# A change to a kernel

A Trainium2 kernel in raw Bass. Each change is traced through the code before it is run; then its result is given, and at the end why.

## The inputs

From the reference program:

~~~python
kernel_name = 'mk_decoder_postln_d1_seqx_r4_1e8efe'
~~~

The reference program's inputs, by name, type and shape:

~~~text
x: float32 [16, 112, 1024]
ctx_4096: float32 [16, 375, 1024]
L0_attn_w_gate: float32 [2752, 1024]
L0_attn_w_up: float32 [2752, 1024]
L0_attn_w_down: float32 [1024, 2752]
L0_xattn_Wq: float32 [1024, 1024]
L0_xattn_Wk: float32 [1024, 256]
L0_xattn_Wv: float32 [1024, 256]
L0_xattn_Wo: float32 [1024, 1024]
L0_ffn_qweight: int32 [1024, 128]
L0_ffn_qscale: float32 [8, 1024]
L0_ffn_qzeros: int32 [8, 1024]
~~~

## The kernel

This version passes the check below. Parts that the changes do not touch are left out, as marked.

~~~python
from contextlib import ExitStack
import concourse.bass as bass
from concourse import mybir
F32 = mybir.dt.float32
F32R = mybir.dt.float32r
BF16 = mybir.dt.bfloat16
I32 = mybir.dt.int32
I16 = mybir.dt.int16
ALU = mybir.AluOpType
ACT = mybir.ActivationFunctionType
AX_X = mybir.AxisListType.X
P = 128
B, S, D = 16, 112, 1024
C = 375
CP = C + 1
I = 2752
KD = D // P
MI = (I + P - 1) // P
MI_FULL = I // P
TAIL = I - MI_FULL * P
ZEROED = I // 2
G, GB = 4, 4
T = GB * S
H, KV, HD = 32, 8, 32
REP = H // KV
KT = 3
KN = C // KT
VW = 3 * HD
SCALE = float(HD) ** -0.5
EPS = 1e-5
QG = 128
NQ = D // QG
class Bufs:
    def __init__(self, nc, ctx, tag):
        self.nc, self.ctx, self.tag = nc, ctx, tag
    def sb(self, name, shape, dt):
        return self.ctx.enter_context(self.nc.sbuf_tensor(f"{self.tag}_{name}", shape, dt))
    def ps(self, name, shape, dt):
        return self.ctx.enter_context(self.nc.psum_tensor(f"{self.tag}_{name}", shape, dt))
    def sem(self, name):
        return self.ctx.enter_context(self.nc.semaphore(f"{self.tag}_{name}"))
def matmul3(nc, out, wh, wl, xh, xl, first, last):
    nc.tensor.matmul(out, wh, xh, start=first, stop=False)
    nc.tensor.matmul(out, wh, xl, start=False, stop=False)
    return nc.tensor.matmul(out, wl, xh, start=False, stop=last)
# ... lines 46 to 59 left out
        def _(sp):
            sp.dma_start(packed[:], q_weight.rearrange("(o p) c -> p o c", p=P)).then_inc(loaded, 16)
            sp.dma_start(scale[:], q_scale).then_inc(loaded, 16)
            sp.dma_start(zero_i[:], q_zero).then_inc(loaded, 16)
            sp.wait_ge(copied, KD)
            sp.dma_start(w3_dram, w_io[:]).then_inc(stored, 16)
            sp.wait_ge(stored, 16)
# ... lines 67 to 82 left out
        def _(pe):
            for k in range(KD):
                if k == 0:
                    pe.wait_ge(unpacked, KD)
                if k >= 2:
                    pe.wait_ge(copied, k - 1)
                for o in range(KD):
                    last = nc.tensor.transpose(pt[k % 2][:, o, :], w_oi[:, o, k * P:(k + 1) * P], ident_b[:])
                last.then_inc(tr, 1)
        @block.scalar
        def _(act):
            for k in range(KD):
                act.wait_ge(tr, k + 1)
                nc.scalar.copy(w_io[:, k, :], pt[k % 2][:].rearrange("p o c -> p (o c)")).then_inc(copied, 1)
def context_pass(nc, ctx_t, w_kv, kd, vd):
    KVD = KV * HD
    NB = 5
    with ExitStack() as ctx:
# ... lines 101 to 116 left out
        PAIRS = B // 2
        @block.sync
        def _(sp):
            def load(n, p):
                sp.wait_ge(lo_done, n + 1)
                sp.dma_start(c_raw[p][:, :, 0:C], ctx_t[n]).then_inc(loaded[p], 16)
            def store(n, p):
                sp.wait_ge(evac, NB * (n + 2))
                sp.dma_start(kd[n], k_out[p][:].bitcast(F32).rearrange("p m h c -> p (m h c)")).then_inc(stored[p], 16)
                sp.dma_start(vd[n], v_out[p][:].rearrange("p t v w -> p (t v w)")).then_inc(stored[p], 16)
# ... lines 127 to 142 left out
        def _(act):
            act.wait_ge(w_loaded, 16)
            nc.scalar.copy(w_hi[:], w_raw[:]).then_inc(w_hi_done, 1)
            with act.Fori(0, PAIRS) as i:
                for p in range(2):
                    act.wait_ge(loaded[p], 16 * i + 16)
                    act.wait_ge(used, 2 * i + p + 1)
                    nc.scalar.copy(c_hi[p][:], c_raw[p][:]).then_inc(hi_done, 1)
        @block.gpsimd
        def _(pool):
            pool.sem_inc(lo_done, 2)
            for p in range(2):
                nc.gpsimd.memset(c_raw[p][:, :, C:CP], 0.0).then_inc(pads, 1)
                nc.gpsimd.memset(v_out[p][:, :, :, HD:VW], 1.0).then_inc(pads, 1)
            pool.wait_ge(w_hi_done, 1)
            nc.gpsimd.tensor_tensor(w_lo[:], w_raw[:], w_hi[:].bitcast(F32), ALU.subtract).then_inc(w_split, 1)
            with pool.Fori(0, PAIRS) as i:
                for p in range(2):
                    pool.wait_ge(hi_done, 2 * i + p + 1)
                    nc.gpsimd.tensor_tensor(c_lo[p][:], c_raw[p][:], c_hi[p][:].bitcast(F32),
                                            ALU.subtract).then_inc(lo_done, 1)
# ... lines 164 to 202 left out
class Selection:
    AIM = ZEROED + 3.5
    GAINS = (1.0, 1.0, 0.7, 0.5, 0.4, 0.25)
    MEDIAN = 0.7526
    DENSITY = 1903.0
    SAMPLE = 512
    def __init__(self, nc, dve, m, keys, keep, scratch):
        self.nc, self.dve, self.keys, self.keep, self.scratch = nc, dve, keys, keep, scratch
        f = lambda name, shape, dt=F32: m.sb("sel_" + name, shape, dt)
        self.found, self.bit, self.trial, self.low = (f(n, [S, GB], I32) for n in ("found", "bit", "trial", "low"))
        self.left, self.count, self.bound, self.unit, self.off, self.off2, self.key = (
            f(n, [S, GB]) for n in ("left", "count", "bound", "unit", "off", "off2", "key"))
        self.top = f("top", [S, GB, 8])
        self.order = f("order", [S, 8])
        self.pick = f("pick", [S, GB, 8])
        self.bad = f("bad", [P, 32])
        self.bad_turned = f("bad_turned", [P, 32])
        self.bad_any = f("bad_any", [P, 1], I32)
    def start(self):
        nc = self.nc
        nc.vector.memset(self.bad[:], 0.0)
        for n in range(8):
            nc.vector.memset(self.order[:, n:n + 1], float(n))
        self.dve.drain()
    def count_keys(self, bound, op):
        for b in range(GB):
            self.nc.vector.tensor_scalar(self.keep[:, b, 0:I], self.keys[:, b, :], bound[:, b:b + 1], None,
                                         op, ALU.add, accum_out=self.count[:, b:b + 1])
        self.dve.drain()
# ... lines 232 to 271 left out
    def any_bad(self):
        return sum((self.dve.value_load(self.bad_any[q:q + 1, 0:1], min_val=0, max_val=1)
                    for q in range(32, P, 32)), self.dve.value_load(self.bad_any[0:1, 0:1], min_val=0, max_val=1))
# ... lines 275 to 308 left out
def gated_pass(nc, x_t, w_gu, w_d, w_d_tail, ident_f, ident_b, y_dram):
    DC = 3
    N_CH = 2 * MI + KD * DC
    RAW, SPL = 4, 2
    N_EV = 2 * MI + KD
    SPLIT_AT = {KD + 2: 2 * MI + 2, 2 * KD + 2: 2 * MI + 3}
    with ExitStack() as ctx:
# ... lines 316 to 329 left out
        with nc.sbuf_tensor("gp_act", [P, MI, T], F32) as act_t, nc.sbuf_tensor("gp_keys", [S, GB, I], F32) as keys:
            pass
        with nc.sbuf_tensor("gp_h_hi", [P, MI, T], F32R) as h_hi, nc.sbuf_tensor("gp_h_lo", [P, MI, T], F32R) as h_lo:
# ... lines 333 to 344 left out
        def rows(t):
            return P if t < MI_FULL else TAIL
        def tiles(c):
            return range(KD * c, min(KD * c + KD, MI))
        sums, upto = [0] * RAW, []
        for c in range(N_CH):
            sums[c % RAW] += 32 if c >= 2 * MI and (c - 2 * MI) % DC == DC - 1 else 16
            upto.append(sums[c % RAW])
        @block.sync
        def _(sp):
            def load_x(g):
                sp.wait_ge(x_lo_done, KD * g + 1)
                sp.dma_start(x_raw[:], x_t[g]).then_inc(x_loaded, 16)
            def store_y(g, j):
                sp.wait_ge(evac, N_EV * g + 2 * MI + j + 3)
                sp.dma_start(y_dram[g, j], y[j % 2][:]).then_inc(y_stored[j % 2], 16)
            for s in y_stored:
                sp.sem_inc(s, 1)
            with sp.Fori(0, G) as g:
                load_x(g)
                for c in range(N_CH):
                    slot, sem = raw[c % RAW], raw_loaded[c % RAW]
                    sp.wait_ge(lo_done, N_CH * g + c + 1)
                    if c < 2 * MI:
                        n = rows(c % MI)
                        sp.dma_start(slot[:, :, 0:n], w_gu[c // MI, :, :, (c % MI) * P:(c % MI) * P + n]
                                     if n < P else w_gu[c // MI, :, :, (c % MI) * P:(c % MI + 1) * P]).then_inc(sem, 16)
                    else:
                        j, cc = divmod(c - 2 * MI, DC)
                        full = [t for t in tiles(cc) if t < MI_FULL]
# ... lines 375 to 383 left out
        def part(t, c):
            if c < 2 * MI:
                return [t[:, :, 0:rows(c % MI)]]
            cc = (c - 2 * MI) % DC
            if cc < DC - 1:
                return [t[:, :, :]]
            n = len(tiles(cc)) - 1
            return [t[:, 0:n, :], t[0:TAIL, n, :]]
        @block.scalar
        def _(act):
            act.sem_inc(evac, 2)
            act.sem_inc(keyed, 2)
            with act.Fori(0, G) as g:
                def split_hi(c):
                    act.wait_ge(raw_loaded[c % RAW], sums[c % RAW] * g + upto[c])
                    act.wait_ge(used, N_CH * g + c + 1)
                    for o, i in zip(part(w_hi[c % SPL], c), part(raw[c % RAW], c)):
                        last = nc.scalar.copy(o, i)
                    last.then_inc(hi_done, 1)
                def make_keys(t):
                    n = rows(t)
                    act.wait_ge(turned, MI * g + t + 1)
                    nc.scalar.activation(keys[:, :, t * P:t * P + n], ptr[t % 2][:, :, 0:n],
                                         ACT.Abs).then_inc(keyed, 1)
                act.wait_ge(x_loaded, 16 * g + 16)
                act.wait_ge(used, N_CH * g + 2)
                for k in range(KD):
                    nc.scalar.copy(x_hi[:, k, :], x_raw[:, k, :]).then_inc(x_hi_done, 1)
                split_hi(0)
                split_hi(1)
                for c in range(MI):
                    n = rows(c)
                    act.wait_ge(used, N_CH * g + c + 3)
                    nc.scalar.activation(act_t[0:n, c, :], acc[c % 2][0:n, 0:T], ACT.Silu).then_inc(evac, 1)
                    split_hi(c + 2)
                    if c >= 1:
                        make_keys(c - 1)
                make_keys(MI - 1)
                for c in range(MI, 2 * MI):
# ... lines 423 to 425 left out
                    nc.scalar.copy(up[c % 2][0:n, :], acc[c % 2][0:n, 0:T]).then_inc(evac, 1)
                    split_hi(c + 2)
                for t in range(MI):
                    n = rows(t)
                    act.wait_ge(masked, MI * g + t + 3)
                    nc.scalar.copy(h_hi[0:n, t, :], h[t % 2][0:n, :]).then_inc(h_hi_done, 1)
                    if t in SPLIT_AT:
                        split_hi(SPLIT_AT[t])
                for j in range(KD):
                    for cc in range(DC):
                        c = 2 * MI + DC * j + cc
                        act.wait_ge(used, N_CH * g + c + 3)
                        if 2 * MI + 4 <= c + 2 < N_CH:
                            split_hi(c + 2)
                    act.wait_ge(y_stored[j % 2], 16 * (KD // 2) * g + 16 * (j // 2) + 1)
                    nc.scalar.copy(y[j % 2][:], acc[j % 2][:, 0:T]).then_inc(evac, 1)
# ... lines 442 to 452 left out
                def split_lo(c):
                    pool.wait_ge(hi_done, N_CH * g + c + 1)
                    for o, i, hi in zip(part(w_lo[c % SPL], c), part(raw[c % RAW], c), part(w_hi[c % SPL], c)):
                        last = nc.gpsimd.tensor_tensor(o, i, hi.bitcast(F32), ALU.subtract)
                    last.then_inc(lo_done, 1)
# ... lines 458 to 503 left out
                def turn(t):
                    pe.wait_ge(evac, N_EV * g + t + 3)
                    pe.wait_ge(keyed, MI * g + t + 1)
                    for b in range(GB):
                        last = nc.tensor.transpose(ptr[t % 2][:, b, :], act_t[:, t, b * S:(b + 1) * S], ident_f[:])
                    last.then_inc(turned, 1)
                def turn_mask(t):
                    pe.wait_ge(masked, MI * g + t + 1)
                    for b in range(GB):
                        last = nc.tensor.transpose(pmk[t % 2][:, b, :], keep[:, b, t * P:(t + 1) * P],
                                                   ident_b[0:S, 0:S])
                    last.then_inc(masks, 1)
# ... lines 516 to 529 left out
                for j in range(KD):
                    pe.wait_ge(evac, N_EV * g + 2 * MI + j + 1)
                    for cc in range(DC):
                        c = 2 * MI + DC * j + cc
                        pe.wait_ge(lo_done, N_CH * g + c + RAW + 1)
                        for t in tiles(cc):
                            n, s = rows(t), t - KD * cc
                            if j == 0:
                                if t + 2 < MI:
                                    turn_mask(t + 2)
                                pe.wait_ge(h_lo_done, MI * g + t + 3)
                            last = matmul3(nc, acc[j % 2][:, 0:T], w_hi[c % SPL][0:n, s, :], w_lo[c % SPL][0:n, s, :],
                                           h_hi[0:n, t, :], h_lo[0:n, t, :], t == 0, t == MI - 1)
                        last.then_inc(used, 1)
def layer_norm(nc, dve, src, stats, mv, var_eps, rstd, dst, ready, rooted, value):
    for n in range(2):
        nc.vector.bn_stats(stats[:, n, :], src[:, n * 512:(n + 1) * 512])
    dve.drain()
    nc.vector.bn_aggr(mv[:], stats[:].rearrange("p n s -> p (n s)"))
    dve.drain()
    nc.vector.tensor_scalar(var_eps[:], mv[:, 1:2], EPS, None, ALU.add).then_inc(ready, 1)
    dve.wait_ge(rooted, value)
    return nc.vector.tensor_scalar(dst, src, mv[:, 0:1], rstd[:, 0:1], ALU.subtract, ALU.mult)
def query_pass(nc, x_tok, y_dram, w_q, ident_f, y1_dram, qd):
    with ExitStack() as ctx:
        m = Bufs(nc, ctx, "qp")
        y_t = [m.sb(f"y_t{i}", [P, KD, T], F32) for i in range(1)]
        xs = m.sb("xs", [S, GB, D], F32)
        y1 = m.sb("y1", [S, GB, D], F32)
        y1_hi = m.sb("y1_hi", [P, KD, T], F32R)
        y1_lo = m.sb("y1_lo", [P, KD, T], F32R)
        wq_raw = m.sb("wq_raw", [P, KD, D], F32)
        wq_hi = m.sb("wq_hi", [P, KD, D], F32R)
        wq_lo = m.sb("wq_lo", [P, KD, D], F32R)
        q_out = [m.sb(f"q_out{i}", [P, 2, T], F32R) for i in range(2)]
        stats = m.sb("stats", [S, 2, 6], F32)
        mv = m.sb("mv", [S, 2], F32)
        var_eps = m.sb("var_eps", [S, 1], F32)
        rstd = m.sb("rstd", [S, 1], F32)
        neg_half = m.sb("neg_half", [S, 1], F32)
        p_tok = m.ps("p_tok", [S, D], F32)
        p_turn = [m.ps(f"p_turn{i}", [P, 4, P], F32) for i in range(2)]
        p_q = [m.ps(f"p_q{i}", [P, 512], F32) for i in range(2)]
        names = ("w_loaded", "w_hi_done", "w_split", "loaded", "tok", "added", "ready", "rooted", "normed",
                 "turned", "t_hi", "t_lo", "proj", "q_hi", "q_lo", "y1_stored", "half")
        (w_loaded, w_hi_done, w_split, loaded, tok, added, ready, rooted, normed,
         turned, t_hi, t_lo, proj, q_hi, q_lo, y1_stored, half) = (m.sem(n) for n in names)
        q_stored = [m.sem(f"q_stored{i}") for i in range(2)]
        block = ctx.enter_context(nc.Block())
        @block.sync
        def _(sp):
            for s in (y1_stored, *q_stored):
                sp.sem_inc(s, 1)
            sp.dma_start(wq_raw[:], w_q).then_inc(w_loaded, 16)
            with sp.Fori(0, G) as g:
                sp.wait_ge(added, GB * g + 1)
                sp.dma_start(y_t[0][:], y_dram[g].rearrange("k p t -> p k t")).then_inc(loaded, 16)
                sp.dma_start(xs[:], x_tok[g]).then_inc(loaded, 16)
                for b in range(GB):
                    sp.wait_ge(normed, GB * g + b + 1)
                    sp.dma_start(y1_dram[GB * g + b], y1[:, b, :]).then_inc(y1_stored, 16)
                for j in range(KV):
                    sp.wait_ge(q_lo, KV * g + j + 3)
                    for s in range(2):
                        sp.dma_start(qd[g, :, s].rearrange("b p m q -> p m b q")[:, j],
                                     q_out[j % 2][:, s, :].bitcast(F32).rearrange("p (b q) -> p b q", q=S)).then_inc(q_stored[j % 2], 16)
            sp.wait_ge(y1_stored, 16 * B + 1)
            for s in q_stored:
                sp.wait_ge(s, 16 * G * KV + 1)
        @block.gpsimd
        def _(pool):
            nc.gpsimd.memset(neg_half[:], -0.5).then_inc(half, 1)
            pool.wait_ge(w_hi_done, 1)
            nc.gpsimd.tensor_tensor(wq_lo[:], wq_raw[:], wq_hi[:].bitcast(F32), ALU.subtract).then_inc(w_split, 1)
            pool.wait_ge(half, 1)
            with pool.Fori(0, B) as n:
                pool.wait_ge(ready, n + 1)
                nc.gpsimd.tensor_tensor(rstd[:], var_eps[:], neg_half[:], ALU.pow).then_inc(rooted, 1)
        @block.scalar
        def _(act):
            act.wait_ge(w_loaded, 16)
            nc.scalar.copy(wq_hi[:], wq_raw[:]).then_inc(w_hi_done, 1)
            with act.Fori(0, G) as g:
                for b in range(GB):
                    for i in range(2):
                        act.wait_ge(turned, 2 * GB * g + 2 * b + i + 1)
                        if b == 0 and i == 0:
                            act.wait_ge(proj, KV * g + 1)
                        nc.scalar.copy(y1_hi[:, 4 * i:4 * i + 4, b * S:(b + 1) * S],
                                       p_turn[i][:, :, 0:S]).then_inc(t_hi, 1)
                for j in range(KV):
                    act.wait_ge(proj, KV * g + j + 2)
                    act.wait_ge(q_stored[j % 2], 16 * KV * g + 32 * (j // 2) + 1)
                    nc.scalar.copy(q_out[j % 2][:, 0, :], p_q[j % 2][:, 0:T]).then_inc(q_hi, 1)
        @block.vector
        def _(dve):
            dve.sem_inc(t_lo, 2)
            dve.sem_inc(q_lo, 2)
            dve.sem_inc(added, 1)
            with dve.Fori(0, G) as g:
                def lo_part(b):
                    for i in range(2):
                        dve.wait_ge(t_hi, 2 * GB * g + 2 * b + i + 1)
                        nc.vector.tensor_tensor(y1_lo[:, 4 * i:4 * i + 4, b * S:(b + 1) * S], p_turn[i][:, :, 0:S],
                                                y1_hi[:, 4 * i:4 * i + 4, b * S:(b + 1) * S].bitcast(F32),
                                                ALU.subtract).then_inc(t_lo, 1)
                dve.wait_ge(y1_stored, 16 * GB * g + 1)
                for b in range(GB):
                    dve.wait_ge(tok, GB * g + b + 1)
                    nc.vector.tensor_tensor(xs[:, b, :], xs[:, b, :], p_tok[:], ALU.add).then_inc(added, 1)
                    dve.drain()
                    layer_norm(nc, dve, xs[:, b, :], stats, mv, var_eps, rstd, y1[:, b, :], ready, rooted,
                               GB * g + b + 1).then_inc(normed, 1)
                    if b >= 1:
                        lo_part(b - 1)
                lo_part(GB - 1)
                for j in range(KV):
                    dve.wait_ge(q_hi, KV * g + j + 1)
                    nc.vector.tensor_tensor(q_out[j % 2][:, 1, :], p_q[j % 2][:, 0:T],
                                            q_out[j % 2][:, 0, :].bitcast(F32), ALU.subtract).then_inc(q_lo, 1)
        @block.tensor
        def _(pe):
            pe.sem_inc(proj, 1)
            pe.wait_ge(w_split, 1)
            with pe.Fori(0, G) as g:
                def to_tokens(b):
                    pe.wait_ge(added, GB * g + b + 1)
                    for k in range(KD):
                        last = nc.tensor.transpose(p_tok[:, k * P:(k + 1) * P], y_t[0][:, k, b * S:(b + 1) * S],
                                                   ident_f[:])
                    last.then_inc(tok, 1)
                pe.wait_ge(loaded, 32 * g + 32)
                to_tokens(0)
                for b in range(GB):
                    if b + 1 < GB:
                        to_tokens(b + 1)
                    pe.wait_ge(normed, GB * g + b + 1)
                    for i in range(2):
                        pe.wait_ge(t_lo, 2 * GB * g + 2 * b + i + 1)
                        for k in range(4):
                            kk = 4 * i + k
                            last = nc.tensor.transpose(p_turn[i][:, k, 0:S], y1[:, b, kk * P:(kk + 1) * P],
                                                       ident_f[0:S, 0:S])
                        last.then_inc(turned, 1)
                pe.wait_ge(t_lo, 2 * GB * g + 2 * GB + 2)
                for j in range(KV):
                    pe.wait_ge(q_lo, KV * g + j + 1)
                    for k in range(KD):
                        w = slice(j * P, (j + 1) * P)
                        last = matmul3(nc, p_q[j % 2][:, 0:T], wq_hi[:, k, w], wq_lo[:, k, w],
                                       y1_hi[:, k, :], y1_lo[:, k, :], k == 0, k == KD - 1)
                    last.then_inc(proj, 1)
def attention_pass(nc, kd, vd, qd, y1_dram, w_o, w3_dram, ident_f, out):
    STACK = 3 * HD
    KR = STACK + 2
    with ExitStack() as ctx:
        m = Bufs(nc, ctx, "ap")
        qs = [m.sb(f"qs{i}", [KR, REP, KV, S], F32R) for i in range(2)]
        ks = [m.sb(f"ks{i}", [KR, 2, 4, CP], F32R) for i in range(2)]
        vs = [m.sb(f"vs{i}", [KN, KT, KV, VW], F32) for i in range(2)]
        y1 = [m.sb(f"y1{i}", [S, D], F32) for i in range(2)]
        probs = [m.sb(f"probs{i}", [KN, KT, T], F32) for i in range(2)]
        wo_raw = [m.sb(f"wo_raw{i}", [P, D], F32) for i in range(2)]
        wo_hi = m.sb("wo_hi", [P, KD, D], F32R)
        wo_lo = m.sb("wo_lo", [P, KD, D], F32R)
        w3 = m.sb("w3", [P, KD, D], BF16)
        n_max = m.sb("n_max", [S, H], F32)
        nm_hi = m.sb("nm_hi", [H, S], F32R)
        nm_lo = m.sb("nm_lo", [H, S], F32R)
        o_num = [m.sb(f"o_num{i}", [P, T], F32) for i in range(2)]
        o_den = [m.sb(f"o_den{i}", [P, T], F32) for i in range(2)]
        o_t = m.sb("o_t", [P, KD, S], F32)
        o_hi = m.sb("o_hi", [P, KD, S], F32R)
        o_lo = m.sb("o_lo", [P, KD, S], F32R)
        y2 = m.sb("y2", [S, D], F32)
        y2_t = m.sb("y2_t", [P, KD, S], BF16)
        lin = m.sb("lin", [S, D], BF16)
        fin = m.sb("fin", [S, D], F32)
        stats = m.sb("stats", [S, 2, 6], F32)
        mv = m.sb("mv", [S, 2], F32)
        var_eps = m.sb("var_eps", [S, 1], F32)
        rstd = m.sb("rstd", [S, 1], F32)
        neg_half = m.sb("neg_half", [S, 1], F32)
        p_s = [m.ps(f"p_s{i}", [S, 512], F32) for i in range(2)]
        p_t = [m.ps(f"p_t{i}", [P, 512], F32) for i in range(2)]
        p_o = m.ps("p_o", [P, 512], F32)
        p_turn = m.ps("p_turn", [P, 512], F32)
        p_y = m.ps("p_y", [S, D], F32)
        names = ("w_loaded", "ones", "half", "scored", "maxed", "nm_turned", "nmh", "nml", "t_scored", "exped",
                 "pv", "o_taken", "normed_o", "o_hi_done", "turned", "turn_read", "proj", "y2_done", "lin_mm", "lin_done",
                 "ready", "rooted", "o_lo_done", "fin_done", "wo_hi_done", "wo_lo_done")
        (w_loaded, ones, half, scored, maxed, nm_turned, nmh, nml, t_scored, exped,
         pv, o_taken, normed_o, o_hi_done, turned, turn_read, proj, y2_done, lin_mm, lin_done,
         ready, rooted, o_lo_done, fin_done, wo_hi_done, wo_lo_done) = (m.sem(n) for n in names)
        loaded = [m.sem(f"loaded{i}") for i in range(2)]
        wo_loaded = [m.sem(f"wo_loaded{i}") for i in range(2)]
        nm_put = m.sem("nm_put")
        stored = m.sem("stored")
        block = ctx.enter_context(nc.Block())
        N_LOAD = 3 + 6 + 1 + 1
        AHEAD = (0, 3, 6, 3, 6, 5, 3, 6)
        BEHIND = 1
        GROUPS = ((0, 1, 2), (3, 4, 5), (6, 7))
        NG = len(GROUPS)
        GROUP_OF = {h: g for g, heads in enumerate(GROUPS) for h in heads}
        def ahead(h):
            return range(sum(AHEAD[:h]), sum(AHEAD[:h + 1]))
        def turns(eng, turn):
            turn(0, 0, True, False)
            with eng.Fori(0, B // 2 - 1) as i:
                turn(2 * i + 1, 1, True, True)
                turn(2 * i + 2, 0, True, True)
            turn(B - 1, 1, False, True)
        @block.sync
        def _(sp):
            def load(n, p):
                sp.wait_ge(pv, KV * n - KV + 2)
                fetch(n, p)
            def fetch(n, p):
                for part, s in enumerate((0, 0, 1)):
                    sp.dma_start(qs[p][part * HD:(part + 1) * HD].bitcast(F32).rearrange("d j m q -> d j (m q)"),
                                 qd[n, s]).then_inc(loaded[p], 16)
                for part, s in enumerate((0, 1, 0)):
                    for mk in range(2):
                        sp.dma_start(ks[p][part * HD:(part + 1) * HD, mk].bitcast(F32),
                                     kd[n, mk, s]).then_inc(loaded[p], 16)
                sp.dma_start(vs[p][:].rearrange("p t v w -> p (t v w)"), vd[n]).then_inc(loaded[p], 16)
                if not isinstance(n, int) or n > 1:
                    sp.wait_ge(y2_done, n)
                sp.dma_start(y1[p][:], y1_dram[n]).then_inc(loaded[p], 16)
            def put_max(n, p):
                sp.wait_ge(nml, n + 1)
                sp.dma_start(qs[p][STACK:STACK + 1].bitcast(F32).rearrange("o j m q -> o (j m) q"),
                             nm_hi[:].bitcast(F32)).then_inc(nm_put, 16)
                sp.dma_start(qs[p][STACK + 1:KR].bitcast(F32).rearrange("o j m q -> o (j m) q"),
                             nm_lo[:].bitcast(F32)).then_inc(nm_put, 16)
            def store(n):
                sp.wait_ge(fin_done, n + 1)
                sp.dma_start(out[n], fin[:]).then_inc(stored, 16)
            def turn(n, p, next_, last_):
                if next_:
                    load(n + 1, 1 - p)
                if last_:
                    store(n - 1)
                if next_:
                    put_max(n + 1, 1 - p)
            sp.sem_inc(nm_put, 1)
            sp.sem_inc(stored, 1)
            fetch(0, 0)
            sp.dma_start(w3[:], w3_dram).then_inc(w_loaded, 16)
            for k in range(KD):
                if k >= 2:
                    sp.wait_ge(wo_lo_done, k - 1)
                sp.dma_start(wo_raw[k % 2][:], w_o[:, k, :]).then_inc(wo_loaded[k % 2], 16)
            put_max(0, 0)
            turns(sp, turn)
            store(B - 1)
            sp.wait_ge(stored, 16 * B + 1)
        @block.gpsimd
        def _(pool):
            nc.gpsimd.memset(neg_half[:], -0.5).then_inc(half, 1)
            pool.wait_ge(half, 1)
            for p in range(2):
                nc.gpsimd.memset(ks[p][STACK:KR].bitcast(F32), 1.0).then_inc(ones, 1)
            pool.wait_ge(ones, 2)
            for k in range(KD):
                pool.wait_ge(wo_hi_done, k + 1)
                nc.gpsimd.tensor_tensor(wo_lo[:, k, :], wo_raw[k % 2][:], wo_hi[:, k, :].bitcast(F32),
                                        ALU.subtract).then_inc(wo_lo_done, 1)
            pool.wait_ge(wo_lo_done, KD)
            def root(x):
                pool.wait_ge(ready, x + 1)
                nc.gpsimd.tensor_tensor(rstd[:], var_eps[:], neg_half[:], ALU.pow).then_inc(rooted, 1)
            def turn(n, p, next_, last_):
                for g in range(NG):
                    if last_ and g == 0:
                        root(2 * n - 1)
                        pool.wait_ge(rooted, 2 * n)
                    heads = slice(GROUPS[g][0], GROUPS[g][-1] + 1)
                    pool.wait_ge(o_hi_done, NG * n + g + 1)
                    nc.gpsimd.tensor_tensor(o_lo[:, heads, :], o_t[:, heads, :], o_hi[:, heads, :].bitcast(F32),
                                            ALU.subtract).then_inc(o_lo_done, 1)
                pool.wait_ge(o_lo_done, NG * n + NG + NG)
                root(2 * n)
                pool.wait_ge(rooted, 2 * n + 1)
            pool.sem_inc(o_lo_done, NG)
            turns(pool, turn)
            root(2 * B - 1)
        @block.scalar
        def _(act):
            def max_hi(n):
                act.wait_ge(nm_turned, n + 1)
                if not isinstance(n, int) or n > 0:
                    act.wait_ge(nm_put, 32 * n + 1)
                nc.scalar.activation(nm_hi[:], p_turn[0:H, 0:S], ACT.Copy, scale=-1.0).then_inc(nmh, 1)
            def evacuate(dst, count):
                for i in range(2):
                    act.wait_ge(turned, count + i + 1)
                    nc.scalar.copy(dst[:, 4 * i:4 * i + 4, :],
                                   p_turn[:].rearrange("p (k s) -> p k s", k=4)[:, :, 0:S]).then_inc(turn_read, 1)
            def take(n, p, h):
                g = GROUP_OF[h]
                buf, rows = (p * NG + g) % 2, slice((h - GROUPS[g][0]) * HD, (h - GROUPS[g][0] + 1) * HD)
                act.wait_ge(pv, KV * n + h + 3)
                if h == GROUPS[g][0]:
                    act.wait_ge(normed_o, NG * n + g - 2 + 1 + NG)
                nc.scalar.copy(o_num[buf][rows, :], p_o[0:HD, 0:T])
                nc.scalar.copy(o_den[buf][rows, :], p_o[HD:2 * HD, 0:T]).then_inc(o_taken, 1)
            def split_hi(n, g):
                heads = slice(GROUPS[g][0], GROUPS[g][-1] + 1)
                act.wait_ge(normed_o, NG * n + g + 1 + NG)
                if g == 0:
                    act.wait_ge(proj, n + 1)
                nc.scalar.copy(o_hi[:, heads, :], o_t[:, heads, :]).then_inc(o_hi_done, 1)
            def behind(n):
                evacuate(y2_t, 2 * n)
                act.wait_ge(lin_mm, n + 1)
                nc.scalar.copy(lin[:], p_y[:]).then_inc(lin_done, 1)
            def turn(n, p, next_, last_):
                for h in range(KV):
                    for t in range(KT):
                        x = h * KT + t
                        act.wait_ge(t_scored, KV * KT * n + x + 1)
                        if t == 0:
                            act.wait_ge(pv, KV * n + h + 1)
                        nc.scalar.activation(probs[h % 2][:, t, :], p_t[x % 2][0:KN, 0:T], ACT.Exp,
                                             scale=SCALE).then_inc(exped, 1)
                    if h >= 1:
                        take(n, p, h - 1)
                    if last_ and h == BEHIND:
                        behind(n - 1)
                    if h >= 2 and h - 2 == GROUPS[GROUP_OF[h - 2]][-1]:
                        split_hi(n, GROUP_OF[h - 2])
                if next_:
                    max_hi(n + 1)
                take(n, p, KV - 1)
                split_hi(n, NG - 1)
            act.sem_inc(turn_read, 1)
            act.sem_inc(exped, 2)
            act.sem_inc(o_taken, 1)
            act.sem_inc(lin_done, 1)
            for k in range(KD):
                act.wait_ge(wo_loaded[k % 2], 16 * (k // 2 + 1))
                nc.scalar.copy(wo_hi[:, k, :], wo_raw[k % 2][:]).then_inc(wo_hi_done, 1)
            max_hi(0)
            turns(act, turn)
            behind(B - 1)
        @block.vector
        def _(dve):
            def maxima(n, xs):
                for x in xs:
                    h, j = divmod(x, REP)
                    dve.wait_ge(scored, H * n + x + 1)
                    nc.vector.reduce_max(n_max[:, j * KV + h:j * KV + h + 1], p_s[x % 2][:, 0:C],
                                         AX_X).then_inc(maxed, 1)
            def max_lo(n):
                dve.wait_ge(nmh, n + 1)
                nc.vector.scalar_tensor_tensor(out=nm_lo[:], in0=p_turn[0:H, 0:S], scalar=-1.0,
                                               in1=nm_hi[:].bitcast(F32), op0=ALU.mult,
                                               op1=ALU.subtract).then_inc(nml, 1)
            def divide(n, p, g):
                buf, rows = (p * NG + g) % 2, len(GROUPS[g]) * HD
                dve.wait_ge(o_taken, KV * n + GROUPS[g][-1] + 2)
                dve.wait_ge(o_lo_done, NG * n + g + 1)
                for half_ in (slice(0, T // 2), slice(T // 2, T)):
                    nc.vector.reciprocal(o_den[buf][0:rows, half_], o_den[buf][0:rows, half_])
                    yield
                dve.drain()
                for r, h in enumerate(GROUPS[g]):
                    for j in range(REP):
                        q = slice(j * S, (j + 1) * S)
                        last = nc.vector.tensor_tensor(o_t[j * HD:(j + 1) * HD, h, :],
                                                       o_num[buf][r * HD:(r + 1) * HD, q],
                                                       o_den[buf][r * HD:(r + 1) * HD, q], ALU.mult)
                    if h == GROUPS[g][-1]:
                        last.then_inc(normed_o, 1)
                    yield
            def behind(n):
                dve.wait_ge(lin_done, n + 2)
                dve.wait_ge(stored, 16 * n + 1)
                nc.vector.tensor_tensor(fin[:], lin[:], y2[:], ALU.add)
                dve.drain()
                layer_norm(nc, dve, fin[:], stats, mv, var_eps, rstd, fin[:], ready, rooted,
                           2 * n + 2).then_inc(fin_done, 1)
            def turn(n, p, next_, last_):
                for h in range(KV):
                    whole_group = h >= 1 and h - 1 == GROUPS[GROUP_OF[h - 1]][-1]
                    steps = divide(n, p, GROUP_OF[h - 1]) if whole_group else iter(())
                    for x in ahead(h) if next_ else ():
                        maxima(n + 1, (x,))
                        next(steps, None)
                    for _ in steps:
                        pass
                    if last_ and h == BEHIND + 1:
                        behind(n - 1)
                if next_:
                    max_lo(n + 1)
                for _ in divide(n, p, NG - 1):
                    pass
                dve.wait_ge(proj, n + 2)
                nc.vector.tensor_tensor(y2[:], p_y[:], y1[p][:], ALU.add)
                dve.drain()
                layer_norm(nc, dve, y2[:], stats, mv, var_eps, rstd, y2[:], ready, rooted,
                           2 * n + 1).then_inc(y2_done, 1)
            dve.sem_inc(maxed, 2)
            dve.sem_inc(normed_o, NG)
            dve.sem_inc(y2_done, 1)
            maxima(0, range(H))
            max_lo(0)
            turns(dve, turn)
            behind(B - 1)
        @block.tensor
        def _(pe):
            def first_scores(n, p, xs, most):
                for _, x in zip(range(most), xs):
                    h, j = divmod(x, REP)
                    pe.wait_ge(maxed, H * n + x + 1)
                    nc.tensor.matmul(p_s[x % 2][:, 0:CP], qs[p][0:STACK, j, h, :],
                                     ks[p][0:STACK, h // 4, h % 4, :], start=True, stop=True).then_inc(scored, 1)
            def turn_maxima(n, reads):
                pe.wait_ge(maxed, H * n + H + 2)
                pe.wait_ge(turn_read, reads + 1)
                nc.tensor.transpose(p_turn[0:H, 0:S], n_max[:], ident_f[0:S, 0:S]).then_inc(nm_turned, 1)
            def second_scores(n, p, h, between):
                for t in range(KT):
                    x = h * KT + t
                    pe.wait_ge(exped, KV * KT * n + x + 1)
                    nc.tensor.matmul(p_t[x % 2][0:KN, 0:T], ks[p][0:KR, h // 4, h % 4, t * KN:(t + 1) * KN],
                                     qs[p][:, :, h, :], start=True, stop=True).then_inc(t_scored, 1)
                    between()
            def values(n, p, h, between):
                pe.wait_ge(exped, KV * KT * n + KT * h + KT + 2)
                pe.wait_ge(o_taken, KV * n + h + 1)
                for t in range(KT):
                    last = nc.tensor.matmul(p_o[0:VW, 0:T], vs[p][:, t, h, :], probs[h % 2][:, t, :],
                                            start=(t == 0), stop=(t == KT - 1))
                    if t == KT - 1:
                        last.then_inc(pv, 1)
                    between()
            def turn_both(src, count):
                for i in range(2):
                    pe.wait_ge(turn_read, count + i + 1)
                    for k in range(4):
                        kk = 4 * i + k
                        last = nc.tensor.transpose(p_turn[:, k * P:k * P + S], src[:, kk * P:(kk + 1) * P],
                                                   ident_f[0:S, 0:S])
                    last.then_inc(turned, 1)
                pe.wait_ge(turn_read, count + 3)
            def linear():
                for c in range(2):
                    cols = slice(c * 512, (c + 1) * 512)
                    for k in range(KD):
                        last = nc.tensor.matmul(p_y[:, cols], y2_t[:, k, :], w3[:, k, cols],
                                                start=(k == 0), stop=(k == KD - 1))
                last.then_inc(lin_mm, 1)
            def behind(n):
                pe.wait_ge(y2_done, n + 2)
                pe.wait_ge(nml, n + 2 if not isinstance(n, int) or n < B - 1 else B)
                turn_both(y2, 2 * n)
                linear()
            def turn(n, p, next_, last_):
                pe.wait_ge(nm_put, 32 * n + 33)
                for h in range(KV):
                    xs = iter(ahead(h) if next_ else ())
                    if next_ and sum(AHEAD[:h]) == 0 < AHEAD[h]:
                        await_load(n + 1, 1 - p)
                    def between():
                        first_scores(n + 1, 1 - p, xs, 1)
                    second_scores(n, p, h, between)
                    if h >= 1:
                        values(n, p, h - 1, between)
                    if last_ and h == BEHIND:
                        behind(n - 1)
                if next_:
                    turn_maxima(n + 1, 2 * n)
                values(n, p, KV - 1, lambda: None)
                pe.wait_ge(lin_done, n + 1)
                for g, heads in enumerate(GROUPS):
                    pe.wait_ge(o_lo_done, NG * n + g + 1 + NG)
                    for c in range(2):
                        cols = slice(c * 512, (c + 1) * 512)
                        for k in heads:
                            last = matmul3(nc, p_y[:, cols], o_hi[:, k, :], o_lo[:, k, :], wo_hi[:, k, cols],
                                           wo_lo[:, k, cols], k == 0, k == KD - 1)
                last.then_inc(proj, 1)
            def await_load(n, p):
                if isinstance(n, int):
                    pe.wait_ge(loaded[p], 16 * N_LOAD * (n // 2 + 1))
                else:
                    pe.wait_ge(loaded[p], 8 * N_LOAD * (n + 2 - p))
            pe.sem_inc(pv, 2)
            pe.sem_inc(proj, 1)
            pe.wait_ge(ones, 2)
            await_load(0, 0)
            first_scores(0, 0, iter(range(H)), H)
            turn_maxima(0, 0)
            pe.wait_ge(w_loaded, 16)
            pe.wait_ge(wo_lo_done, KD)
            turns(pe, turn)
            behind(B - 1)
def make_identities(nc, ident_f, ident_b):
    with ExitStack() as ctx:
        zeroed = ctx.enter_context(nc.semaphore("id_zeroed"))
        made = ctx.enter_context(nc.semaphore("id_made"))
        block = ctx.enter_context(nc.Block())
        @block.gpsimd
        def _(pool):
            nc.gpsimd.memset(ident_f[:], 0.0).then_inc(zeroed, 1)
            pool.wait_ge(zeroed, 1)
            nc.gpsimd.affine_select(out=ident_f[:], in_=ident_f[:], compare_op=ALU.not_equal, fill=1.0, base=0,
                                    pattern=[[-1, P]], channel_multiplier=1).then_inc(made, 1)
            pool.wait_ge(made, 1)
            nc.gpsimd.tensor_copy(ident_b[:], ident_f[:]).then_inc(made, 1)
def build(nc, a, out):
    kd = nc.dram_tensor("k_scratch", (B, P, 2 * 2 * CP), F32, kind="Internal").ap()
    vd = nc.dram_tensor("v_scratch", (B, KN, KT * KV * VW), F32, kind="Internal").ap()
    qd = nc.dram_tensor("q_scratch", (G, GB, 2, P, KV, S), F32, kind="Internal").ap()
    yd = nc.dram_tensor("y_scratch", (G, KD, P, T), F32, kind="Internal").ap()
    y1d = nc.dram_tensor("y1_scratch", (B, S, D), F32, kind="Internal").ap()
    w3d = nc.dram_tensor("w3_scratch", (P, KD, D), BF16, kind="Internal").ap()
    with ExitStack() as ctx:
        ident_f = ctx.enter_context(nc.sbuf_tensor("ident_f", [P, P], F32))
        ident_b = ctx.enter_context(nc.sbuf_tensor("ident_b", [P, P], BF16))
        make_identities(nc, ident_f, ident_b)
        dequant_pass(nc, a["q_weight"], a["q_scale"], a["q_zero"], ident_b, w3d)
        context_pass(nc, a["ctx_t"], a["w_kv"], kd, vd)
        gated_pass(nc, a["x_t"], a["w_gu"], a["w_d"], a["w_d_tail"], ident_f, ident_b, yd)
        query_pass(nc, a["x_tok"], yd, a["w_q"], ident_f, y1d, qd)
        k_v = kd.rearrange("b (v d) (m s c) -> b m s d v c", d=HD, m=2, s=2)
        q_v = qd.rearrange("g b s (j d) m q -> (g b) s d j (m q)", d=HD)
        attention_pass(nc, k_v, vd, q_v, y1d, a["w_o"], w3d, ident_f, out)
def kernel(x, ctx_4096, L0_attn_w_gate, L0_attn_w_up, L0_attn_w_down, L0_xattn_Wq, L0_xattn_Wk, L0_xattn_Wv,
           L0_xattn_Wo, L0_ffn_qweight, L0_ffn_qscale, L0_ffn_qzeros):
    import numpy as np
    import concourse.bacc as bacc
    from concourse.bass_utils import run_bass_kernel_spmd as run
    def tiles(w):
        w = np.asarray(w)
        return np.ascontiguousarray(w.reshape(-1, P, w.shape[1]).transpose(1, 0, 2))
    x = np.asarray(x)
    ctx_ = np.asarray(ctx_4096)
    wd = np.asarray(L0_attn_w_down)
    wd_full = wd[:, :MI_FULL * P].reshape(KD, P, MI_FULL, P)
    wd_tail = wd[:, MI_FULL * P:].reshape(KD, P, TAIL)
    arrays = {
        "x_t": np.ascontiguousarray(x.reshape(G, T, KD, P).transpose(0, 3, 2, 1)),
        "x_tok": np.ascontiguousarray(x.reshape(G, GB, S, D).transpose(0, 2, 1, 3)),
        "ctx_t": np.ascontiguousarray(ctx_.reshape(B, C, KD, P).transpose(0, 3, 2, 1)),
        "w_gu": np.stack([tiles(np.asarray(L0_attn_w_gate).T), tiles(np.asarray(L0_attn_w_up).T)]),
        "w_d": np.ascontiguousarray(wd_full.transpose(0, 3, 2, 1)),
        "w_d_tail": np.ascontiguousarray(wd_tail.transpose(0, 2, 1)),
        "w_kv": tiles(np.concatenate([np.asarray(L0_xattn_Wk), np.asarray(L0_xattn_Wv)], axis=1)),
        "w_q": tiles(L0_xattn_Wq),
        "w_o": tiles(L0_xattn_Wo),
        "q_weight": np.asarray(L0_ffn_qweight),
        "q_scale": np.ascontiguousarray(np.asarray(L0_ffn_qscale).reshape(NQ, KD, P).transpose(2, 1, 0)),
        "q_zero": np.ascontiguousarray(np.asarray(L0_ffn_qzeros).reshape(NQ, KD, P).transpose(2, 1, 0)),
    }
    nc = bacc.Bacc("TRN2", target_bir_lowering=False, num_devices=1)
    aps = {n: nc.dram_tensor(f"in_{n}", v.shape, mybir.dt.from_np(v.dtype), kind="ExternalInput").ap()
           for n, v in arrays.items()}
    out = nc.dram_tensor("out_0", (B, S, D), F32, kind="ExternalOutput").ap()
    build(nc, aps, out)
    r = run(nc, [{f"in_{n}": v for n, v in arrays.items()}], core_ids=[0])
    return r.results[0]["out_0"]
~~~

## The check

Each version is built for the chip and then run in the instruction-level simulator with its race detector on. The run must end, and the outputs must be finite and agree with the reference within bounds. A version can fail by a data race, a semaphore race, a deadlock, NaN or inf, wrong values, a read of memory that it has not written, or a refusal by the build. The simulator fills memory that was never written with NaN and refuses most reads of bytes that still belong to an earlier tile. The race detector takes semaphore waits and drains, with what follows from them, as order. Queue order serves between TensorE's matmuls and transposes, except in the row-tile case below; on another engine it does not order a compute instruction's write after an earlier compute instruction's read, whatever the distance. It also counts as data races, when nothing orders them, two engines on one PSUM bank and 32-partition quadrant, reads included; two matmuls from different row tiles of one tiling mode into one bank and quadrant; and two Pool instructions in which different Q7 cores both read or both write the same 16 partitions, the cores being counted from each operand's start partition. A wait on an engine's compute instruction covers its earlier compute instructions. Most reads of SBUF or PSUM bytes last written under another tensor's name are refused, padding included.

## Change 1, to the kernel above

~~~diff
--- before.py
+++ after.py
@@ -727,7 +727,7 @@
         stored = m.sem("stored")
         block = ctx.enter_context(nc.Block())
         N_LOAD = 3 + 6 + 1 + 1
-        AHEAD = (0, 3, 6, 3, 6, 5, 3, 6)
+        AHEAD = (0, 0, 6, 4, 6, 6, 4, 6)
         BEHIND = 1
         GROUPS = ((0, 1, 2), (3, 4, 5), (6, 7))
         NG = len(GROUPS)
~~~

### Trace

1. The diff has one hunk. `AHEAD` goes from `(0, 3, 6, 3, 6, 5, 3, 6)` to `(0, 0, 6, 4, 6, 6, 4, 6)`. It sets, per head h of turn n, which maxima x of turn n+1 the tensor queue scores (`first_scores`, banks `p_s[x % 2]`, semaphore `scored`) and the vector queue reduces (`maxima`, semaphore `maxed`). It also decides where `await_load` sits and how `divide` interleaves. No shape or allocation changes.

2. Is every x still covered? Prefix sums are now 0, 0, 0, 6, 10, 16, 22, 26, 32. So `ahead(2)` = 0..5, `ahead(3)` = 6..9, `ahead(4)` = 10..15, `ahead(5)` = 16..21, `ahead(6)` = 22..25, `ahead(7)` = 26..31. The total is 32 = H, so counts across turns stay consistent.

3. Are there enough `between()` slots? `second_scores` calls it three times, and `values(n, p, h - 1, between)` three more when h >= 1. Six slots cover the largest entry, 6. No score is dropped.

4. Does `await_load` still run once, ahead of the first score? `sum(AHEAD[:h]) == 0 < AHEAD[h]` is false at h=0 (0 < 0) and at h=1 (0 < 0), true at h=2 (0 < 6), and false from h=3, where the sum is 6. It runs at h=2, before that head's first `between`. Loads into `ks` and `qs` stay awaited.

5. Does the order at h=3 still make progress? Take turn 0, n=0, `next_` True, with maxima of turn 1 (H*1 = 32). On the tensor queue, `second_scores(0, 0, 3, between)` emits x = 6, 7, 8 after its three matmuls. Then `values(0, 0, 2, between)` issues t=0 and calls `between()`, which emits x=9; only after that come t=1 and t=2, and `last.then_inc(pv, 1)` belongs to t=2.

6. What does x=9 wait for? `pe.wait_ge(maxed, H * n + x + 1)` gives 32 + 10 = 42. `maxed` starts at 2 through `dve.sem_inc(maxed, 2)`, gains 32 from turn 0's maxima, and then one for each of turn 1's. After maxima 0..6 it is 2 + 32 + 7 = 41. Value 42 requires the maximum for x=7.

7. What stands before x=7 on the vector queue? At h=3, `whole_group` is true since 2 is the last of `GROUPS[0]`, so `steps = divide(n, p, 0)`. The loop does `maxima(n + 1, (x,))` for x=6, then `next(steps, None)`. The first `next` enters the generator: `dve.wait_ge(o_taken, KV * n + GROUPS[g][-1] + 2)`, that is 0 + 2 + 2 = 4, then the first reciprocal, and only then the yield. Maximum 7 is emitted behind that wait on the same in-order queue.

8. Who raises `o_taken` to 4? It starts at 1 (`act.sem_inc(o_taken, 1)`), and takes of heads 0, 1, 2 make it 4. `take(0, 0, 2)` waits `act.wait_ge(pv, KV * n + h + 3)` = 5. `pv` starts at 2 and reaches 5 with the values of heads 0, 1 and 2. The third increment is on t=2 of `values(0, 0, 2)`, which sits behind x=9's wait on the tensor queue.

9. The cycle is closed: tensor at x=9 needs `maxed` 42 from maximum 7; vector needs `o_taken` 4 before maximum 7; the scalar engine needs `pv` 5 before the take of head 2; `pv` 5 needs the tensor queue past x=9. Could another instruction supply any of these? `maxed` is incremented only in `maxima` and at start; `o_taken` only in `take` and at start; `pv` only in `values` and at start. None escapes.

10. Against the earlier constant: `AHEAD[3]` = 3 gave x = 9, 10, 11, all three inside `second_scores`. The last, x=11, waited for `maxed` 44, reached by maximum 9, which precedes the first `next(steps)`. So the tensor queue reached `values` freely. The fourth entry is what crosses into `values`.

11. The same pattern at h=6: `ahead(6)` = 22..25, where x=25 falls in `values(5)` and needs maximum 23, behind `divide` of group 1, which waits for the take of head 5. It would also lock, but h=3 comes first. Heads 2, 4, 5 and 7 have empty `steps`, so their six entries alternate with maxima alone.

12. Weighing: the left-out parts do not bear on this cycle. Coverage and loads close; the cycle of step 9 is independent of timing and arises in the first turn, at head 3. The forecast is a hang of tensor, vector and scalar engines in `attention_pass`, before any output of that pass is stored.

Verdict before the run: it deadlocks (chance of passing: 2 in 100).

### Result

The version deadlocked.

~~~text
DeadlockException: Deadlock detected!
simulate(): machine quiescent with 32 timeline(s) still parked — deadlock:
  core 0 I-5838: parked on SemWait { wait: SyncWait { sync_type: semaphore, id: 168, ant_name: Some("ap_nml"), wait_mode: sem_ge_imm, wait_value: Some(2), wait_reg: None }, receive_overhead_ns: 0 }
  core 0 I-6004: parked on SemWait { wait: SyncWait { sync_type: semaphore, id: 174, ant_name: Some("ap_o_hi_done"), wait_mode: sem_ge_imm, wait_value: Some(1), wait_reg: None }, receive_overhead_ns: 35 }
  core 0 I-6155: parked on SemWait { wait: SyncWait { sync_type: semaphore, id: 171, ant_name: Some("ap_pv"), wait_mode: sem_ge_imm, wait_value: Some(5), wait_reg: None }, receive_overhead_ns: 8 }
  core 0 I-6803: parked on SemWait { wait: SyncWait { sync_type: semaphore, id: 172, ant_name: Some("ap_o_taken"), wait_mode: sem_ge_imm, wait_value: Some(4), wait_reg: None }, receive_overhead_ns: 11 }
  core 0 I-7602: parked on SemWait { wait: SyncWait { sync_type: semaphore, id: 165, ant_name: Some("ap_maxed"), wait_mode: sem_ge_imm, wait_value: Some(42), wait_reg: None }, receive_overhead_ns: 29 }
[cut]
~~~

## Trying a fix

Step 9 found it: tensor waits `ap_maxed` 42, vector `ap_o_taken` 4, scalar `ap_pv` 5; sync (`ap_nml` 2) and pool (`ap_o_hi_done` 1) follow. The message is cut. Vector must emit two maxima before entering `divide`; that also mends head 6 and preserves `AHEAD`.

~~~diff
--- before.py
+++ after.py
@@ -916,7 +916,8 @@
                     whole_group = h >= 1 and h - 1 == GROUPS[GROUP_OF[h - 1]][-1]
                     steps = divide(n, p, GROUP_OF[h - 1]) if whole_group else iter(())
-                    for x in ahead(h) if next_ else ():
+                    for i, x in enumerate(ahead(h) if next_ else ()):
                         maxima(n + 1, (x,))
-                        next(steps, None)
+                        if i >= 1:
+                            next(steps, None)
                     for _ in steps:
                         pass
~~~

At head 3, maxima 6 and 7 now precede the `o_taken` wait. They need only scores from `second_scores`, so x=9 proceeds and `values` completes `pv`. Maxima 22 and 23 do the same for x=25 at head 6. The final loop over `steps` still finishes each division, and no count or buffer changes. A hidden ordering problem from the empty head 1 is the remaining risk, but its loads and `n_max` stay guarded. Chance of passing: 93 in 100.

The patched version passed the check.

The run confirms that the cycle is gone and that no second fault shows under the check; the patched version was not run on a chip. The patch cures the fault and keeps `AHEAD` whole. It gives up one interleaving place: each `divide` with maxima beside it starts one maximum later. The guard `i >= 1` fits an entry of 4; five at head 3 or 6 would need a third maximum first. Head 6 is part of the run that passed, but no run tried it apart from head 3.

## Why change 1 failed

The rule comes from the code: a score issued inside `values` before its t=2 matmul must not need a maximum that the vector queue emits behind the `divide` waiting for that same head's take. Before the change the entries of heads 3 and 6 were both 3, so their scores stayed inside `second_scores`. The Trainium skill's page on debugging hangs lists unsatisfiable semaphore waits as a kernel-level cause, so a chip would hang too (not run).

The trace in hindsight. The forecast was right, and steps 5 to 9 decided it. Step 10 also recounts. The lock at h=6 in step 11 was not reached in the failing run; by the code it would close the same way. The patched version emits maximum 23 before it enters `divide` of group 1, so x=25 is served there. No step that decided the verdict rested on left-out lines.

To carry over. When a change redistributes interleaved work over slots on several in-order queues, check whether any item now falls before an increment that another queue must see before it can serve that item.
